# Graph layer: edge gathers, segment sums, row softmax, dense node update

A Trainium2 kernel in raw Bass, and a series of changes to it. Each change is traced through the code, then its result is given.

The kernel walks 25000 edges in `NS` = 25 slots of `SE` = 1024, and the 100000 nodes in groups of the same size. A setup block loads and folds weights; later blocks gather endpoint rows into `GA` and `GB`, keep feature-major states in `XS` and `XD`, form segment sums, softmax weights and node outputs. Two parities alternate: each has its own half of `GA`, `GB` and `XN`, its own `W[par]` buffers and four PSUM tensors starting at `P[4 * par]`. Every engine runs its own queue, and named semaphores such as `slot_free`, `gathered` and `ends_fm` order the queues against each other.

## The inputs

The reference program's inputs, by name, type and shape:

~~~text
x: float32 [100000, 64]
src: int32 [25000]
dst: int32 [25000]
edge_attr_2: float32 [25000, 2]
L0_gnn_proj_cosim: float32 [64, 64]
L0_gnn_W_ffn: float32 [64, 64]
L0_gnn_b_ffn: float32 [64]
L1_gnn_W_fc: float32 [64, 64]
L1_gnn_W_attn: float32 [1, 386]
L1_gnn_W_edge: float32 [2, 2]
L1_gnn_W_e2n: float32 [64, 2]
L1_gnn_W_m1: float32 [64, 64]
L1_gnn_W_m2: float32 [64, 64]
L2_gnn_W: float32 [64, 256]
L2_gnn_att_src: float32 [1, 4, 64]
L2_gnn_att_dst: float32 [1, 4, 64]
L2_gnn_bias: float32 [64]
L3_gnn_W1: float32 [128, 64]
L3_gnn_b1: float32 [64]
L3_gnn_W2: float32 [64, 64]
L3_gnn_b2: float32 [64]
~~~

## The kernel

This version passes the check below. Parts that the changes do not touch are left out, as marked.

~~~python
import numpy as np
from contextlib import ExitStack
from functools import partial
import concourse.bass as bass
from concourse import mybir
N, D, E = 100000, 64, 25000
SE = 1024
NS = (E + SE - 1) // SE
EP = NS * SE
LASTC = E - (NS - 1) * SE
HW = 512
NG = N // SE
RC = EP // 128
HEADS = 4
EPS = 1e-5
BIG = 3e38
FMAX = 3.4028234663852886e38
PARTS = 3
FAR = 1 << 20
F32, I32, U8, BF16 = mybir.dt.float32, mybir.dt.int32, mybir.dt.uint8, mybir.dt.bfloat16
A = mybir.AluOpType
ACT = mybir.ActivationFunctionType
AX = mybir.AxisListType.X
# ... lines 24 to 44 left out
def together(*parts):
    return lambda T, s, par, k: merge(*(part(T, s, par, k) for part in parts))
# ... lines 47 to 97 left out
def build(nc, a, out):
    ctx = ExitStack()
    with ctx:
        def sb(name, shape, dt=F32):
            return ctx.enter_context(nc.sbuf_tensor(name, shape, dt))
        def dram(name, shape, dt=F32):
            return nc.dram_tensor(name, shape, dt, kind="Internal").ap()
        class Sems:
            def __init__(self, prefix):
                self.prefix, self.made = prefix, {}
            def __call__(self, name):
                if name not in self.made:
                    self.made[name] = nc.alloc_semaphore(name=self.prefix + name)
# ... lines 111 to 119 left out
        XD = sb("XD", [128, NS * HW])
        XS = sb("XS", [128, NS * HW])
        SAME = sb("SAME", [128, NS * HW], U8)
        MORE = sb("MORE", [128, NS * HW], U8)
# ... lines 124 to 129 left out
        GA = sb("GA", [128, 2, HW])
        GB = sb("GB", [128, 2, HW])
        src_f = sb("src_f", [128, 8 * NS])
        count, equal, chunk = (sb(n, [128, 8 * NS]) for n in ("count", "equal", "chunk"))
        unit_row = sb("unit_row", [128, RC], BF16)
        step_up = sb("step_up", [128, 2, RC + 2], BF16)
        first_dst = sb("first_dst", [128, 1])
        cols = sb("cols", [128, 2, HW + 2], I32)
        src_wide = sb("src_wide", [128, SE], I32)
        NW = 9
        work = sb("work", [128, 2 * NW * HW])
        W = [[work[:, (par * NW + i) * HW:(par * NW + i + 1) * HW] for i in range(NW)] for par in range(2)]
        wk = W[0]
        XN = sb("XN", [128, 2, HW])
# ... lines 144 to 165 left out
        XNS = [XN[:, par, :] for par in range(2)]
        SMALL = [small[:, par, :] for par in range(2)]
        P = [ctx.enter_context(nc.psum_tensor(f"P{i}", [128, HW], F32)) for i in range(8)]
        BN = [[P[4 * par][:, :], P[4 * par + 2][:, :], P[4 * par + 3][:, :]] for par in range(2)]
        bff, relub, bias2, b1, b2, eps_t, eps_2 = (vec[:, i:i + 1] for i in (0, 1, 2, 4, 5, 6, 7))
        SRC = [XN[:, :, :].rearrange("p a c -> p (a c)").bitcast(I32), src_wide[:, :]]
# ... lines 172 to 182 left out
        ends = sb("ends", [128, 2 * HEADS])
        carry = cols[0:HEADS, 0, 0:512].bitcast(F32)
        carry_in = sb("carry_in", [128, HEADS])
        def gather_ends(pool, s):
            for buf, look in ((GA, src_i), (GB, dst_i)):
                for j in range(8):
                    pool.indirect_dma_start(buf[:, s % 2, j * D:(j + 1) * D], None, a["x"],
                                            bass.IndirectOffsetOnAxis(ap=look[:, s * 8 + j:s * 8 + j + 1], axis=0)
                                            ).then_inc(SA(f"gathered{s % 2}"), 16)
        S, SA = Sems("su_"), Sems("a_")
        wl = XS[:, 1024:2048]
        wl2 = XS[:, 2048:3072]
        Wsb, Att, Wfc_n, Blk, Wed, We2, Wm, Asum = (wl[:, 0:256], wl[:, 256:768], wl[0:64, 768:896], wl[0:64, 900:906],
                                                    wl[0:2, 908:910], wl2[0:2, 0:64], wl2[:, 64:192], wl2[:, 192:320])
        Wmn = work[0:64, 2048:2304].rearrange("p (k c) -> p k c", k=2)
# ... lines 198 to 200 left out
        with nc.Block() as block:
# ... lines 202 to 204 left out
            def _(sp):
                def ld(dst, src):
                    sp.dma_start(dst, src).then_inc(S("load"), 16)
                    loads[0] += 16
                for t, name in ((src_i, "src_l"), (dst_i, "dst_l"), (seg_i, "next_l")):
                    sp.dma_start(t[:, :], a[name]).then_inc(S("index"), 16)
                sp.wait_ge(S("zero"), 1)
                for h in range(2):
                    lo, hi = h * 64, h * 64 + 64
                    ld(Wsb[lo:hi, :], a["w2l"])
                    for i, name in enumerate(["b_ffn", "bias2", "b1", "b2"]):
                        ld(vec[lo:hi, (0, 2, 4, 5)[i]:(0, 2, 4, 5)[i] + 1], a[name].rearrange("(p o) -> p o", o=1))
                    ld(Wfc_n[:, h * 64:h * 64 + 64], a["wfc"])
# ... lines 218 to 229 left out
                for i, t in enumerate([ident, center, total, fold, ones]):
                    ld(t[:, :], a["const"][:, i * 128:(i + 1) * 128])
                ld(work[0:PARTS * 2 * HEADS, 2560:2560 + (HEADS + 1) * 128], a["spread"])
                sp.wait_ge(S("load"), loads[0])
                sp.sem_inc(S("loaded"), 1)
                sp.wait_ge(S("fill"), 1)
                sp.dma_start(table[0][EP:2 * EP, :].rearrange("(p c) f -> p (c f)", p=128), XD[:, :]).then_inc(S("init"), 16)
                sp.wait_ge(S("init"), 16)
            @block.gpsimd
            def _(pool):
                pool.iota(row_i[:, :].rearrange("p (s j) -> p s j", j=8), [[SE, NS], [1, 8]], base=0,
                          channel_multiplier=8).then_inc(S("iota"), 1)
                pool.memset(XD[:, :], 0.0).then_inc(S("fill"), 1)
                pool.wait_ge(S("index_ready"), 1)
                for s in range(2):
                    gather_ends(pool, s)
            @block.vector
            def _(dve):
                step = [0]
                def link(ins):
                    step[0] += 1
                    ins.then_inc(S("dve"), 1)
                    dve.wait_ge(S("dve"), step[0])
                for t in [proj, wffn, wfc, w1s, w2, eprj, *wh]:
                    dve.memset(t[:, :], 0.0)
                for t in [one_l, two_l, car]:
                    dve.memset(t[:, :], 0.0)
                link(dve.memset(W1a, 0.0))
                dve.nop().then_inc(S("blocks_zero"), 1)
                dve.memset(stat[:, :, :], 0.0)
                dve.memset(before, 0)
                dve.memset(eps_2, EPS * EPS)
                dve.memset(unit_row[:, :], 1.0)
                dve.memset(step_up[:, 0, RC:RC + 1], 1.0)
                dve.memset(step_up[:, 1, RC:RC + 1], 0.0)
                link(dve.memset(eps_t, EPS))
                dve.nop().then_inc(S("zero"), 1)
                dve.wait_ge(S("index"), 48)
                link(dve.tensor_tensor(t_i[:, :], dst_i[:, :], seg_i[:, :], A.is_equal))
                link(dve.scalar_tensor_tensor(seg_i[:, :], t_i[:, :], float(FAR), dst_i[:, :], A.mult, A.add))
                link(dve.tensor_scalar(dst_i[:, :], dst_i[:, :], float(N - 1), None, A.min))
                dve.nop().then_inc(S("index_ready"), 1)
                dve.wait_ge(S("loaded"), 1)
                dve.wait_ge(S("block_load"), 16 * 20)
                dve.wait_ge(S("iota"), 1)
                dve.tensor_copy(spread[:, :], work[0:PARTS * 2 * HEADS, 2560:2560 + (HEADS + 1) * 128])
                link(dve.tensor_copy(src_f[:, :].rearrange("p (s h q) -> p s h q", h=2, q=4),
                                     src_i[:, :].rearrange("p (s q h) -> p s h q", h=2, q=4)))
                link(dve.tensor_tensor(grow, row_neg[:, :].bitcast(I32), before, A.subtract))
# ... lines 279 to 305 left out
                link(dve.tensor_tensor(w1d[:, :], W1a, w1s[:, :], A.subtract))
                dve.nop().then_inc(S("folded"), 1)
                dve.wait_ge(S("pe"), 1)
                link(dve.tensor_copy(CW, P[0][:, 0:128]))
# ... lines 310 to 315 left out
                for k in range(2):
                    link(dve.tensor_copy(grad[:, k:k + 3:2], P[3][:, 4 + 2 * k:6 + 2 * k]))
                dve.nop().then_inc(S("cw"), 1)
                dve.wait_ge(S("pe"), 2)
                link(dve.tensor_copy(chain[:, :], P[4][:, 0:128]))
# ... lines 321 to 324 left out
            def _(pe):
                pe.wait_ge(S("folded"), 1)
                pe.matmul(P[0][:, 0:128], center[:, :], IW, start=True, stop=True)
                pe.matmul(P[1][:, 0:6], Wfc_n, Blk, start=True, stop=True)
                for h in range(2):
                    pe.matmul(P[2][64 * h:64 * h + 2, 0:64], Wed, We2, start=True, stop=True)
                    pe.matmul(P[2][64 * h:64 * h + 2, 64:65], Wed, we_t, start=True, stop=True)
                for k in range(2):
                    last = pe.matmul(P[3][:, 4 + 2 * k:6 + 2 * k], Wmn[:, k, :], Blk[:, 1 + k:5 + k:3], start=True, stop=True)
                last.then_inc(S("pe"), 1)
                pe.wait_ge(S("cw"), 1)
                pe.transpose(P[5][:, 0:128], CW, ident[:, :]).then_inc(S("pet"), 1)
                pe.wait_ge(S("cwt"), 1)
                pe.matmul(P[4][:, 0:128], wk[0][:, 0:128], center[:, :], start=True, stop=True).then_inc(S("pe"), 1)
            @block.scalar
            def _(act):
                act.wait_ge(S("blocks_zero"), 1)
                for lo in (0, 64):
                    for t, name in blocks:
                        act.dma_start(t[lo:lo + 64, lo:lo + 64], a[name]).then_inc(S("block_load"), 16)
                    for k in range(HEADS):
                        act.dma_start(wh[k][lo:lo + 64, lo:lo + 64], a["w2l"][:, k * D:(k + 1) * D]).then_inc(S("block_load"), 16)
                act.wait_ge(S("pet"), 1)
                act.activation(wk[0][:, 0:128], P[5][:, 0:128], ACT.Copy).then_inc(S("cwt"), 1)
        S.done()
        def at(t, s):
            return t[:, bass.ds(s * HW, HW)]
        def rows_of(t, first):
            return t[bass.ds(first, SE), :].rearrange("(p j) f -> p (j f)", p=128)
        def gather_rounds(pool, S, look, table_k):
            for s in range(NS):
                par = s % 2
                pool.wait_ge(S(f"slot_free{par}"), s // 2 + 1)
                for j in range(8):
                    pool.indirect_dma_start(GA[:, par, j * D:(j + 1) * D], None, table_k,
                                            bass.IndirectOffsetOnAxis(ap=look[:, s * 8 + j:s * 8 + j + 1], axis=0)
                                            ).then_inc(S(f"gathered{par}"), 16)
        def transpose4(pe, dst, src):
            for q in range(4):
                ins = pe.transpose(dst[:, q * 128:(q + 1) * 128], src[:, q * 128:(q + 1) * 128], ident[:, :])
            return ins
# ... lines 366 to 376 left out
        def norm_pe(pe, T, s, par, k, far=False):
            yield 0
            pe.wait_ge(T("u"), k)
            for q in range(4):
                ins = pe.matmul(norm_bank(par, far)[:, q * 128:(q + 1) * 128], W[par][4][:, q * 128:(q + 1) * 128], center[:, :],
                                start=True, stop=True)
            ins.then_inc(T("centred"), 1)
        def back_pe(pe, T, s, par, k):
            yield 0
# ... lines 386 to 424 left out
        BACK = [W[0][5], W[1][5]]
        def pass_back(dve, S, run=None):
# ... lines 427 to 430 left out
            def body(s, par, k, n):
                dve.wait_ge(S(f"back_free{par}"), k)
                settle(dve, S("settled"))
                B = BACK[par]
# ... lines 435 to 451 left out
        def keep_back(act, S, s, par, n):
            act.wait_ge(S("back_carry0"), n)
            act.activation(at(XD, (NS - 1) - s), BACK[par], ACT.Copy).then_inc(S(f"back_free{par}"), 1)
        def zero_carry(dve, S, value=0.0):
            dve.memset(car[:, :], value).then_inc(S("carry_start"), 1)
            dve.wait_ge(S("carry_start"), 1)
# ... lines 458 to 463 left out
        def dense_pe(pe, T, par, k, b):
            VT = W[par][0]
            yield b
            pe.wait_ge(T("vt"), k)
            if not (isinstance(k, int) and k == 1):
                pe.wait_ge(T("y0"), k - 1)
            for w, p in ((center, BN[par][1]), (chain, BN[par][2])):
                for q in range(4):
                    ins = pe.matmul(p[:, q * 128:(q + 1) * 128], VT[:, q * 128:(q + 1) * 128], w[:, :], start=True, stop=True)
                ins.then_inc(T("dense_mm"), 1)
        def dense_square(act, T, par, k, b):
            yield b
# ... lines 476 to 481 left out
        def biased(dve, T, par, k):
            Y = W[par][2]
# ... lines 484 to 487 left out
        def node_load(sp, T, par, k, first):
            yield 0
            sp.wait_ge(T("xn_free"), k)
            sp.dma_start(XNS[par], rows_of(a["x"], first)).then_inc(T("xn"), 16)
        def node_store(sp, T, par, k, first):
            yield 6
            sp.wait_ge(T("out_ready"), k)
            sp.dma_start(rows_of(out, first), W[par][3]).then_inc(T("out_stored"), 16)
        def node_pe(pe, T, n, par, k):
            yield 0
            pe.wait_ge(T("xn"), k * 16)
            transpose4(pe, BN[par][0], XNS[par]).then_inc(T("xt"), 1)
            pe.wait_ge(T("xt"), k)
            pe.sem_inc(T("xn_free"), 1)
            yield from dense_pe(pe, T, par, k, 2)
        def node_act1(act, T, n, par, k):
            yield 1
            act.wait_ge(T("xt"), k)
            act.activation(W[par][0], BN[par][0], ACT.Identity, bias=relub).then_inc(T("vt"), 1)
            yield from dense_square(act, T, par, k, 3)
        def node_act2(act, T, n, par, k):
            yield 1
            act.wait_ge(T("ss1"), k)
            double_root(act, T, par, 2, 0, "sd1")
        def node_act3(act, T, n, par, k):
            yield 0
            act.wait_ge(T("y"), k)
# ... lines 515 to 517 left out
            double_root(act, T, par, 5, 4, "sd2")
        def node_dve2(dve, T, n, par, k):
            yield from dense_sum(dve, T, par, k, 0)
            yield 2
# ... lines 522 to 524 left out
            biased(dve, T, par, k)
        def node_dve3(dve, T, n, par, k):
            yield 1
            dve.wait_ge(T("sq2"), k)
# ... lines 529 to 535 left out
        NODES = 2 * NS
        def is_node(n, base):
            return not isinstance(n, int) or base + n <= NG
        def is_last(n, base):
            return isinstance(n, int) and base + n == NG
        def first_of(n, base):
            return N - SE if is_last(n, base) else (n + base) * SE
        def only(base, *stages):
            def of_node(stage):
                return lambda T, n, par, k: stage(T, n, par, k) if is_node(n, base) else None
            return [stage and of_node(stage) for stage in stages]
        def nodes_sync(sp, S, base, *owns):
            def load(T, n, par, k):
                yield from node_load(sp, T, par, k, first_of(n, base))
            def store(T, n, par, k):
                if is_last(n, base):
                    yield 6
                    sp.wait_ge(S(f"out_stored{1 - par}"), 16 * ((n + 1) // 2 + 1))
                yield from node_store(sp, T, par, k, first_of(n, base))
            for par in range(2):
                sp.sem_inc(S(f"out_stored{par}"), 16)
            paced(sp, S, only(base, load, None, None, store), owns)
            count = min(NODES, NG + 1 - base)
            for par in range(2):
                sp.wait_ge(S(f"out_stored{par}"), 16 * ((count + 1 - par) // 2 + 1))
        def nodes_tensor(pe, S, base, *owns):
            for par in range(2):
                pe.sem_inc(S(f"xn_free{par}"), 1)
            paced(pe, S, only(base, None, partial(node_pe, pe)), owns)
        def nodes_scalar(act, S, base, *owns):
            paced(act, S, only(base, None, partial(node_act1, act), partial(node_act2, act), partial(node_act3, act)), owns)
        def nodes_vector(dve, S, base, *owns):
            paced(dve, S, only(base, None, None, partial(node_dve2, dve), partial(node_dve3, dve)), owns)
        def softmax_rows(block, S, logits, weights, K, slope, own):
            view = lambda i: work[:, i * 1024:i * 1024 + K * RC].rearrange("p (h c) -> p h c", h=K)
            L, T, R, X = (view(i) for i in range(4))
            LO, XO = (g[:, :, :].rearrange("p a c -> p (a c)")[:, 0:K * RC].rearrange("p (h c) -> p h c", h=K) for g in (GA, GB))
# ... lines 573 to 576 left out
            def _(sp):
                for t, lo in ((L, 0), (T, K), (LO, 2 * K)) if own else ((L, 0),):
                    for h in range(K):
                        src = logits[lo + h, :] if own else logits
                        sp.dma_start(t[:, h, :], src.rearrange("(p c) -> p c", p=128)).then_inc(S("load"), 16)
                sp.wait_ge(S("weights"), 1)
                for part in range(PARTS):
                    for h in range(K):
                        sp.dma_start(weights[part * K + h, :].rearrange("(p c) -> p c", p=128),
                                     half[part][:, h * RC:(h + 1) * RC]).then_inc(S("store"), 16)
                sp.wait_ge(S("store"), 16 * K * PARTS)
            rounds = [0]
            @block.vector
            def _(dve):
                step = [0]
                def link(ins):
                    step[0] += 1
                    ins.then_inc(S("dve"), 1)
                    dve.wait_ge(S("dve"), step[0])
                def scan(src, dst, mask, op0, op1, start, down=False):
# ... lines 597 to 604 left out
                    link(dve.tensor_copy(ends[:, HEADS:HEADS + K], red[:, 0:1].to_broadcast([128, K])))
                    dve.nop().then_inc(S("ends"), 1)
                    dve.wait_ge(S("ends_row"), r)
                    link(dve.tensor_copy(carry[0:K, 0:256], P[0][0:K, 0:256]))
# ... lines 609 to 616 left out
                def spread(t, dst):
                    link(dve.tensor_tensor(t, t, all_(row_last), A.mult))
                    scan(t, dst, row_more, A.mult, A.add, 0.0, down=True)
                dve.wait_ge(S("load"), 16 * K * (1 + 2 * own))
                if own:
                    link(dve.tensor_tensor(L, L, T, A.add))
# ... lines 623 to 631 left out
                link(dve.tensor_tensor(L, L, R, A.subtract))
                dve.nop().then_inc(S("shifted"), 1)
                dve.wait_ge(S("exp"), 1 + own)
                scan(X, T, row_same, A.mult, A.add, 0.0)
# ... lines 636 to 642 left out
                for part in range(PARTS):
                    link(dve.tensor_copy(half[part], flat if part == 0 else rest))
                    if part < PARTS - 1:
                        link(dve.tensor_tensor(rest, flat if part == 0 else rest, half[part], A.subtract))
                dve.nop().then_inc(S("weights"), 1)
            @block.scalar
            def _(act):
                act.wait_ge(S("shifted"), 1)
                act.activation(X, L, ACT.Exp).then_inc(S("exp"), 1)
                if own:
                    act.activation(XO, LO, ACT.Exp).then_inc(S("exp"), 1)
            @block.tensor
            def _(pe):
                for r, down in enumerate((False, True, False, True)):
                    pe.wait_ge(S("ends"), r + 1)
                    pe.transpose(P[0][0:K, 0:128], ends[:, 0:K], ident[:, :])
                    pe.transpose(P[0][0:K, 128:256], ends[:, HEADS:HEADS + K], ident[:, :]).then_inc(S("ends_row"), 1)
                    pe.wait_ge(S("carry"), r + 1)
                    src = carry[0:K, 257:385] if down else carry[0:K, 256:384]
                    pe.transpose(P[1][:, 0:K], src, ident[0:K, 0:K]).then_inc(S("carry_in"), 1)
        with nc.Block() as block:
            @block.gpsimd
            def _(pool):
                for s in range(2, NS):
                    pool.wait_ge(SA(f"slot_free{s % 2}"), s // 2)
                    gather_ends(pool, s)
            ends_bank = lambda par, side: P[4 * par + side][:, :]
            block_of = lambda par, q: P[4 * par + q // 2][:, q % 2 * 256:q % 2 * 256 + RC + 1]
            steps = lambda par: W[par][8].bitcast(BF16)
            @block.tensor
            def _(pe):
                def edge(T, s, par, k):
                    first = isinstance(k, int) and k == 1
                    yield 0
                    pe.wait_ge(T("gathered"), k * 256)
                    if not first:
                        pe.wait_ge(T("ranked"), 2 * k - 2)
                    transpose4(pe, ends_bank(par, 0), GA[:, par, :])
                    transpose4(pe, ends_bank(par, 1), GB[:, par, :]).then_inc(T("ends_fm"), 1)
                    dense = dense_pe(pe, T, par, k, 2)
                    yield next(dense)
# ... lines 684 to 691 left out
                def lookup(T, s, par, k):
# ... lines 693 to 695 left out
                    for h in range(2):
                        if h == 1:
                            yield 3
                            pe.wait_ge(T("ranked"), 2 * k - 1)
                        for q in range(4):
                            for part in range(2):
                                ins = pe.matmul(block_of(par, q), steps(par)[:, h * HW + q * 128:h * HW + (q + 1) * 128],
                                                step_up[:, part, 0:RC + 1], start=(part == 0), stop=(part == 1))
                        ins.then_inc(T("blocks"), 1)
                pipelined(pe, SA, None, edge, lookup)
            @block.scalar
            def _(act):
                def edge(T, s, par, k):
                    bank = ends_bank(par, 0), ends_bank(par, 1)
                    hi, n_cols = (64, LASTC) if isinstance(s, int) and s == NS - 1 else (128, HW)
                    yield 1
                    act.wait_ge(T("ends_fm"), k)
                    act.activation(at(XS, s), bank[0], ACT.Copy)
                    act.activation(at(XD, s), bank[1], ACT.Copy).then_inc(T("ends"), 1)
                    act.activation(W[par][0], bank[0], ACT.Identity, bias=relub).then_inc(T("vt"), 1)
                    act.activation(W[par][1][0:hi, 0:n_cols], bank[0][0:hi, 0:n_cols], ACT.Square,
                                   accum_out=stat[0:hi, 0, bass.ds(s, 1)]).then_inc(T("sum_s"), 1)
                    act.wait_ge(T("sum_s"), k)
                    act.activation(W[par][1][0:hi, 0:n_cols], bank[1][0:hi, 0:n_cols], ACT.Square,
                                   accum_out=stat[0:hi, 1, bass.ds(s, 1)]).then_inc(T("sum_d"), 1)
                    act.wait_ge(T("sum_d"), k)
                    yield from dense_square(act, T, par, k, 3)
                    yield 6
                    act.wait_ge(T("x_em"), k)
                    act.wait_ge(T("stored"), 16 * k)
                    act.activation(W[par][6], bank[1], ACT.Copy).then_inc(T("emb"), 1)
                def norms(T, s, par, k):
                    yield 1
                    act.wait_ge(T("ss1"), k)
# ... lines 730 to 734 left out
                    yield 5
                    act.wait_ge(T("ss2"), k)
                    root(act, T, par, 5, 4, "sd2")
                pipelined(act, SA, None, edge, norms)
            @block.vector
            def _(dve):
                zero_carry(dve, SA)
# ... lines 742 to 744 left out
                def edge(T, s, par, k):
                    V, F = W[par][8], W[par][7]
# ... lines 747 to 753 left out
                    dve.wait_ge(T("ends"), k)
                    dve.tensor_tensor(V, at(XS, s), at(XD, s), A.subtract).then_inc(T("v"), 1)
                    dve.wait_ge(T("v"), k)
                    seg_scan(dve, T, k, V, F, at(SAME, s), A.mult, A.add)
                def norms(T, s, par, k):
                    yield from dense_sum(dve, T, par, k, 0)
                    yield 2
# ... lines 761 to 774 left out
                    dve.tensor_tensor(rows(W[par][5]), rows(W[par][2]), per_row(sm(par, 5)), A.mult).then_inc(T("out_ready"), 1)
                def lookup(T, s, par, k):
                    yield 0
                    dve.wait_ge(T("src_wide"), 16 * k)
# ... lines 779 to 823 left out
        SB = Sems("b_")
# ... lines 825 to 828 left out
                def link(ins):
                    step[0] += 1
                    ins.then_inc(SB("dve"), 1)
                    dve.wait_ge(SB("dve"), step[0])
# ... lines 833 to 861 left out
            def _(pe):
                pe.wait_ge(SB("sums"), 1)
                pe.matmul(P[0][:, 0:2], ones[:, :], red[:, 0:2], start=True, stop=True).then_inc(SB("all"), 1)
            @block.scalar
            def _(act):
                act.wait_ge(SB("all"), 1)
                act.activation(red[:, 2:4], P[0][:, 0:2], ACT.Sqrt).then_inc(SB("norms"), 1)
        SB.done()
        S0 = Sems("c_")
        with nc.Block() as block:
            @block.gpsimd
            def _(pool):
                gather_rounds(pool, S0, look_i, table[0])
            @block.vector
            def _(dve):
# ... lines 877 to 882 left out
                def sums(T, s, par, k):
                    V, F = W[par][8], W[par][7]
# ... lines 885 to 896 left out
            def _(pe):
# ... lines 898 to 907 left out
                def sums(T, s, par, k):
                    bank = P[4 * par][:, :]
                    yield 0
                    pe.wait_ge(T("gathered"), k * 128)
                    transpose4(pe, bank, GA[:, par, :]).then_inc(T("sums_fm"), 1)
                    pe.wait_ge(T("sums_fm"), k)
                    pe.sem_inc(T("slot_free"), 1)
# ... lines 915 to 919 left out
            def _(act):
                def gate(T, s, par, k):
                    yield 2
                    act.wait_ge(T("cos"), k)
                    act.activation(W[par][1], P[4 * par + 1][:, :], ACT.Relu, scale=inv_scale).then_inc(T("relu"), 1)
                    yield 5
                    act.wait_ge(T("clipped"), k)
                    act.activation(W[par][2], W[par][2], ACT.Exp).then_inc(T("gate"), 1)
                def sums(T, s, par, k):
                    yield 3
                    act.wait_ge(T("ffn_mm"), k)
                    act.activation(W[par][3], P[4 * par][:, :], ACT.Relu, bias=bff).then_inc(T("ffn"), 1)
                pipelined(act, S0, gate, sums, partial(norm_act, act))
            @block.sync
            def _(sp):
                storing(sp, S0)
                pipelined(sp, S0, None, None, lambda T, s, par, k: store_table(sp, T, table[1], s, par, k, 6))
                all_stored(sp, S0)
        S0.done()
        S1 = Sems("d_")
        with nc.Block() as block:
            @block.gpsimd
            def _(pool):
                gather_rounds(pool, S1, look_i, table[1])
            @block.vector
            def _(dve):
                pass_back(dve, S1, lambda stage: nodes_vector(dve, S1, 0, (2, stage)))
            @block.tensor
            def _(pe):
                for par in range(2):
                    pe.sem_inc(S1(f"slot_free{par}"), 1)
                    pe.sem_inc(S1(f"fm_kept{par}"), 1)
                def states(T, s, par, k):
                    yield 3
                    pe.wait_ge(S1(f"gathered{par}"), k * 128)
                    pe.wait_ge(S1(f"fm_kept{par}"), k)
                    transpose4(pe, P[4 * par + 1], GA[:, par, :]).then_inc(S1(f"fm{par}"), 1)
                    pe.wait_ge(S1(f"fm{par}"), k)
                    pe.sem_inc(S1(f"slot_free{par}"), 1)
                nodes_tensor(pe, S1, 0, (2, states))
            @block.scalar
            def _(act):
                def states(T, s, par, k):
                    yield 2
                    r_ = (NS - 1) - s
                    act.wait_ge(S1("back_carry0"), 2 * k - 1 + par)
                    hi, c = (64, LASTC) if isinstance(s, int) and s == 0 else (128, HW)
                    act.activation(W[par][8][0:hi, 0:c], BACK[par][0:hi, 0:c], ACT.Copy, accum_out=stat[0:hi, 3, bass.ds(r_, 1)])
                    act.activation(at(XD, r_), BACK[par], ACT.Copy).then_inc(S1(f"back_free{par}"), 1)
                    yield 5
                    act.wait_ge(S1(f"fm{par}"), k)
                    hi, c = (64, LASTC) if isinstance(s, int) and s == NS - 1 else (128, HW)
                    bank = P[4 * par + 1]
                    act.activation(W[par][7][0:hi, 0:c], bank[0:hi, 0:c], ACT.Copy, accum_out=stat[0:hi, 2, bass.ds(s, 1)])
                    act.activation(at(XS, s), bank[:, :], ACT.Copy).then_inc(S1(f"fm_kept{par}"), 1)
                nodes_scalar(act, S1, 0, (2, states))
            @block.sync
            def _(sp):
                nodes_sync(sp, S1, 0)
        S1.done()
        def load_attributes(sp, T, s, par):
            for h in range(2):
                sp.dma_start(W[par][1][64 * h:64 * h + 2, :], a["attr"][:, bass.ds(s * SE + h * HW, HW)]).then_inc(T("eat"), 16)
        def load_weights(sp, T, w, par, s):
            for h in range(2):
                sp.dma_start(weight_rows[par][h:2 * w.shape[0]:2, :], w[:, bass.ds(s * SE + h * HW, HW)]).then_inc(T("weights"), 16)
        S2 = Sems("e_")
        with nc.Block() as block:
            @block.vector
            def _(dve):
                step = [0]
                def link(ins):
                    step[0] += 1
                    ins.then_inc(S2("dve"), 1)
                    dve.wait_ge(S2("dve"), step[0])
                for par in range(2):
# ... lines 996 to 1005 left out
                def stream(s, par, k):
                    T = of(S2, par)
# ... lines 1008 to 1036 left out
            def _(pool):
                pool.memset(small[:, 0, 0:4:2], 0.5).then_inc(S2("exponents"), 1)
                pool.memset(small[:, 0, 1:4:2], 1.0 / 3.0).then_inc(S2("exponents"), 1)
                pool.wait_ge(S2("exponents"), 2)
                pool.wait_ge(S2("abs"), 1)
                pool.tensor_tensor(red[:, 24:28], red[:, 12:16], small[:, 0, 0:4], A.pow).then_inc(S2("root"), 1)
            @block.tensor
            def _(pe):
# ... lines 1045 to 1049 left out
                def stream(s, par, k):
                    T = of(S2, par)
# ... lines 1052 to 1070 left out
            def _(act):
                def stream(s, par, k):
                    T = of(S2, par)
                    hi, c = (64, LASTC) if isinstance(s, int) else (128, HW)
                    yield 1
                    act.wait_ge(T("z"), 2 * k)
                    for side, mu in enumerate((mu_s, mu_d)):
                        act.activation(W[par][3 + side][0:hi, 0:c], P[4 * par + side][0:hi, 0:c], ACT.Square, bias=mu[0:hi, :],
                                       accum_out=stat[0:hi, 4 + 2 * side, bass.ds(s, 1)]).then_inc(T(f"square{side}"), 1)
                    yield 2
                    act.wait_ge(T("logit"), k)
                    act.wait_ge(T("row_free"), k)
                    act.activation(W[par][2][0:2, :], P[4 * par + 2][0:2, :], ACT.Copy).then_inc(T("row"), 1)
                pairs(act, stream)
            @block.sync
            def _(sp):
                for par in range(2):
                    sp.sem_inc(S2(f"row_free{par}"), 1)
                def stream(s, par, k):
                    T = of(S2, par)
                    yield -1
                    sp.wait_ge(T("eat_free"), k)
                    load_attributes(sp, T, s, par)
                    yield 3
                    sp.wait_ge(T("row"), k)
                    sp.dma_start(logit1_d[bass.ds(s * SE, SE)].rearrange("(a c) -> a c", a=2), W[par][2][0:2, :]).then_inc(T("stored"), 16)
                    yield 5
                    sp.wait_ge(T("stored"), k * 16)
                    sp.sem_inc(T("row_free"), 1)
                pairs(sp, stream)
        S2.done()
        SF = Sems("f_")
# ... lines 1103 to 1106 left out
        with nc.Block() as block:
            @block.sync
            def _(sp):
                storing(sp, S3)
                def load(T, s, par, k):
                    yield 0
                    sp.wait_ge(T("in_free"), k)
                    load_attributes(sp, T, s, par)
                    load_weights(sp, T, weight1_d, par, s)
                pipelined(sp, S3, load, None, None, lambda T, s, par, k: store_table(sp, T, table[2], s, par, k, 6))
                all_stored(sp, S3)
            @block.tensor
            def _(pe):
                pe.wait_ge(S3("start"), 1)
                def message(T, s, par, k):
                    yield 0
                    pe.matmul(P[4 * par][:, :], wfc[:, :], at(XS, s), start=True, stop=False)
                    pe.wait_ge(T("eat"), k * 32)
                    pe.wait_ge(T("weights"), k * 32)
                    pe.matmul(P[4 * par + 1][:, :], spread_all, weight_rows[par][0:2 * PARTS, :], start=True, stop=True).then_inc(T("weights_fm"), 1)
                    pe.matmul(P[4 * par][:, :], eprj[:, :], W[par][1], start=False, stop=True).then_inc(T("message"), 1)
                pipelined(pe, S3, None, message, None, partial(norm_pe, pe), partial(back_pe, pe))
            @block.vector
            def _(dve):
# ... lines 1131 to 1144 left out
                def summed(T, s, par, k):
                    V, F = W[par][8], W[par][7]
# ... lines 1147 to 1152 left out
            def _(act):
                def message(T, s, par, k):
                    yield 1
                    act.wait_ge(T("weights_fm"), k)
                    act.activation(W[par][0], P[4 * par + 1][:, :], ACT.Copy).then_inc(T("weights_kept"), 1)
                pipelined(act, S3, None, message, None, partial(norm_act, act))
        S3.done()
        S4 = Sems("h_")
        with nc.Block() as block:
            @block.gpsimd
            def _(pool):
                gather_rounds(pool, S4, look_i, table[2])
            @block.vector
            def _(dve):
                pass_back(dve, S4, lambda stage: nodes_vector(dve, S4, NODES, (2, stage)))
            @block.tensor
            def _(pe):
                for par in range(2):
                    pe.sem_inc(S4(f"slot_free{par}"), 1)
                    pe.sem_inc(S4(f"read{par}"), 1)
                def states(T, s, par, k):
                    yield 3
                    pe.wait_ge(S4(f"gathered{par}"), k * 128)
                    pe.wait_ge(S4(f"read{par}"), k)
                    transpose4(pe, P[4 * par + 1], GA[:, par, :]).then_inc(S4(f"fm{par}"), 1)
                    pe.wait_ge(S4(f"fm{par}"), k)
                    pe.sem_inc(S4(f"slot_free{par}"), 1)
                def logits(T, s, par, k):
                    yield 1
                    pe.wait_ge(S4(f"fm_kept{par}"), k)
                    pe.wait_ge(S4(f"back_free{par}"), k + 1)
                    pe.matmul(P[4 * par + 1][0:24, :], two_l[:, 0:24], at(XS, s), start=True, stop=False)
                    pe.matmul(P[4 * par + 1][0:24, :], two_l[:, 24:48], at(XD, (NS - 1) - s), start=False, stop=True).then_inc(S4(f"parts{par}"), 1)
                nodes_tensor(pe, S4, NODES, (2, states), (4, logits))
            @block.scalar
            def _(act):
                def states(T, s, par, k):
                    yield 2
                    keep_back(act, S4, s, par, 2 * k - 1 + par)
                    yield 5
                    act.wait_ge(S4(f"fm{par}"), k)
                    act.activation(at(XS, s), P[4 * par + 1][:, :], ACT.Copy).then_inc(S4(f"fm_kept{par}"), 1)
                def logits(T, s, par, k):
                    yield 3
                    act.wait_ge(S4(f"row_free{par}"), k)
                    act.wait_ge(S4(f"parts{par}"), k)
                    act.activation(W[par][7][0:24, :], P[4 * par + 1][0:24, :], ACT.Copy).then_inc(S4(f"read{par}"), 1)
                nodes_scalar(act, S4, NODES, (2, states), (4, logits))
            @block.sync
            def _(sp):
                for par in range(2):
                    sp.sem_inc(S4(f"row_free{par}"), 1)
                def logits(T, s, par, k):
                    yield 5
                    sp.wait_ge(S4(f"read{par}"), k + 1)
                    for h in range(2):
                        sp.dma_start(logit2_d[0:HEADS, bass.ds(s * SE + h * HW, HW)], W[par][7][h:8:2, :]).then_inc(S4(f"rows_stored{par}"), 16)
                        sp.dma_start(logit2_d[HEADS:3 * HEADS, bass.ds(((NS - 1) - s) * SE + h * HW, HW)], W[par][7][8 + h:24:2, :]).then_inc(S4(f"rows_stored{par}"), 16)
                def rows_free(T, s, par, k):
                    yield 0
                    sp.wait_ge(S4(f"rows_stored{par}"), k * 64)
                    sp.sem_inc(S4(f"row_free{par}"), 1)
                nodes_sync(sp, S4, NODES, (4, logits), (6, rows_free))
        S4.done()
        SI = Sems("i_")
# ... lines 1218 to 1221 left out
        WB = lambda par, g: P[4 * par + (3, 2, 3, 2)[g]][:, :]
        KEPT = lambda par, g: (XN, GB)[g % 2][:, par, :]
        with nc.Block() as block:
            @block.sync
            def _(sp):
                storing(sp, S5)
                def load(T, s, par, k):
                    yield 0
                    sp.wait_ge(T("weights_free"), k)
                    load_weights(sp, T, weight2_d, par, s)
                pipelined(sp, S5, load, None, None, lambda T, s, par, k: store_table(sp, T, table[3], s, par, k, 6))
                all_stored(sp, S5)
            @block.vector
            def _(dve):
                zero_carry(dve, S5)
                def message(T, s, par, k):
                    DIFF = W[par][8]
                    yield 0
                    dve.tensor_tensor(DIFF, at(XS, s), at(XD, s), A.subtract).then_inc(T("diff"), 1)
                    dve.wait_ge(T("diff"), k)
                    for g in range(HEADS):
# ... lines 1243 to 1245 left out
                def summed(T, s, par, k):
                    F = W[par][7]
# ... lines 1248 to 1282 left out
            def _(act):
                def kept(T, s, par, k):
                    base = HEADS * (k - 1)
                    for g in range(HEADS):
                        yield (1, 1, 4, 4)[g]
                        act.wait_ge(T("weights_fm"), base + g + 1)
                        if g >= 2:
                            act.wait_ge(T("scaled"), base + g - 1)
                        elif not (isinstance(k, int) and k < 2):
                            act.wait_ge(T("scaled"), base - 2 + g + 1)
                        act.activation(KEPT(par, g), WB(par, g), ACT.Copy).then_inc(T("weights_kept"), 1)
                pipelined(act, S5, None, kept, None, partial(norm_act, act, far=True))
# ... lines 1295 to 1298 left out
            def _(dve):
                pass_back(dve, S8)
            @block.scalar
            def _(act):
                supers(act, lambda s, par, k, n: keep_back(act, S8, s, par, n))
# ... lines 1304 to 1380 left out
            def _(act):
                def stream(T, s, par, k):
                    yield 1
                    act.wait_ge(T("fm"), k)
                    act.activation(W[par][1], P[4 * par][:, :], ACT.Copy).then_inc(T("fm_kept"), 1)
                    yield 3
                    act.wait_ge(T("hidden_mm"), k)
                    act.activation(W[par][2], P[4 * par + 1][:, :], ACT.Relu, bias=b1).then_inc(T("hidden"), 1)
                pipelined(act, S6, stream, partial(norm_act, act))
def kernel(**inputs):
# ... lines 1391 to 1421 left out
    for name, v in arrays.items():
        v = np.ascontiguousarray(v)
        given[f"in_{name}"] = v
        aps[name] = nc.dram_tensor(f"in_{name}", v.shape, mybir.dt.from_np(v.dtype), kind="ExternalInput").ap()
    out = nc.dram_tensor("out_x", [N, D], F32, kind="ExternalOutput").ap()
# ... lines 1427 to 1429 left out
~~~

## The check

Each version is built for the chip and then run in the instruction-level simulator with its race detector on. The run must end, and the outputs must be finite and agree with the reference within bounds. A version can fail by a data race (a PSUM bank conflict among them), a semaphore race, a deadlock, NaN or inf, wrong values, a read of memory that it has not written, or a refusal by the build. The simulator fills memory that was never written with NaN and refuses most reads of bytes that still belong to an earlier tile.

## Change 1, to the kernel above

~~~diff
--- before.py
+++ after.py
@@ -183,15 +183,9 @@
         ends = sb("ends", [128, 2 * HEADS])
         carry = cols[0:HEADS, 0, 0:512].bitcast(F32)
         carry_in = sb("carry_in", [128, HEADS])
-        def gather_ends(pool, s):
-            for buf, look in ((GA, src_i), (GB, dst_i)):
-                for j in range(8):
-                    pool.indirect_dma_start(buf[:, s % 2, j * D:(j + 1) * D], None, a["x"],
-                                            bass.IndirectOffsetOnAxis(ap=look[:, s * 8 + j:s * 8 + j + 1], axis=0)
-                                            ).then_inc(SA(f"gathered{s % 2}"), 16)
-        S, SA = Sems("su_"), Sems("a_")
-        wl = XS[:, 1024:2048]
-        wl2 = XS[:, 2048:3072]
+        S = Sems("su_")
+        wl = GA[:, :, :].rearrange("p a c -> p (a c)")
+        wl2 = GB[:, :, :].rearrange("p a c -> p (a c)")
         Wsb, Att, Wfc_n, Blk, Wed, We2, Wm, Asum = (wl[:, 0:256], wl[:, 256:768], wl[0:64, 768:896], wl[0:64, 900:906],
                                                     wl[0:2, 908:910], wl2[0:2, 0:64], wl2[:, 64:192], wl2[:, 192:320])
         Wmn = work[0:64, 2048:2304].rearrange("p (k c) -> p k c", k=2)
@@ -206,11 +200,13 @@
                 def ld(dst, src):
                     sp.dma_start(dst, src).then_inc(S("load"), 16)
                     loads[0] += 16
-                for t, name in ((src_i, "src_l"), (dst_i, "dst_l"), (seg_i, "next_l")):
-                    sp.dma_start(t[:, :], a[name]).then_inc(S("index"), 16)
                 sp.wait_ge(S("zero"), 1)
                 for h in range(2):
                     lo, hi = h * 64, h * 64 + 64
+                    for t, name in blocks:
+                        ld(t[lo:hi, lo:hi], a[name])
+                    for k in range(HEADS):
+                        ld(wh[k][lo:hi, lo:hi], a["w2l"][:, k * D:(k + 1) * D])
                     ld(Wsb[lo:hi, :], a["w2l"])
                     for i, name in enumerate(["b_ffn", "bias2", "b1", "b2"]):
                         ld(vec[lo:hi, (0, 2, 4, 5)[i]:(0, 2, 4, 5)[i] + 1], a[name].rearrange("(p o) -> p o", o=1))
@@ -230,6 +226,9 @@
                 for i, t in enumerate([ident, center, total, fold, ones]):
                     ld(t[:, :], a["const"][:, i * 128:(i + 1) * 128])
                 ld(work[0:PARTS * 2 * HEADS, 2560:2560 + (HEADS + 1) * 128], a["spread"])
+                ld(src_i[:, :], a["src_l"])
+                ld(dst_i[:, :], a["dst_l"])
+                ld(seg_i[:, :], a["next_l"])
                 sp.wait_ge(S("load"), loads[0])
                 sp.sem_inc(S("loaded"), 1)
                 sp.wait_ge(S("fill"), 1)
@@ -240,9 +239,6 @@
                 pool.iota(row_i[:, :].rearrange("p (s j) -> p s j", j=8), [[SE, NS], [1, 8]], base=0,
                           channel_multiplier=8).then_inc(S("iota"), 1)
                 pool.memset(XD[:, :], 0.0).then_inc(S("fill"), 1)
-                pool.wait_ge(S("index_ready"), 1)
-                for s in range(2):
-                    gather_ends(pool, s)
             @block.vector
             def _(dve):
                 step = [0]
@@ -264,15 +260,12 @@
                 dve.memset(step_up[:, 1, RC:RC + 1], 0.0)
                 link(dve.memset(eps_t, EPS))
                 dve.nop().then_inc(S("zero"), 1)
-                dve.wait_ge(S("index"), 48)
+                dve.wait_ge(S("loaded"), 1)
+                dve.wait_ge(S("iota"), 1)
+                dve.tensor_copy(spread[:, :], work[0:PARTS * 2 * HEADS, 2560:2560 + (HEADS + 1) * 128])
                 link(dve.tensor_tensor(t_i[:, :], dst_i[:, :], seg_i[:, :], A.is_equal))
                 link(dve.scalar_tensor_tensor(seg_i[:, :], t_i[:, :], float(FAR), dst_i[:, :], A.mult, A.add))
                 link(dve.tensor_scalar(dst_i[:, :], dst_i[:, :], float(N - 1), None, A.min))
-                dve.nop().then_inc(S("index_ready"), 1)
-                dve.wait_ge(S("loaded"), 1)
-                dve.wait_ge(S("block_load"), 16 * 20)
-                dve.wait_ge(S("iota"), 1)
-                dve.tensor_copy(spread[:, :], work[0:PARTS * 2 * HEADS, 2560:2560 + (HEADS + 1) * 128])
                 link(dve.tensor_copy(src_f[:, :].rearrange("p (s h q) -> p s h q", h=2, q=4),
                                      src_i[:, :].rearrange("p (s q h) -> p s h q", h=2, q=4)))
                 link(dve.tensor_tensor(grow, row_neg[:, :].bitcast(I32), before, A.subtract))
@@ -338,12 +331,6 @@
                 pe.matmul(P[4][:, 0:128], wk[0][:, 0:128], center[:, :], start=True, stop=True).then_inc(S("pe"), 1)
             @block.scalar
             def _(act):
-                act.wait_ge(S("blocks_zero"), 1)
-                for lo in (0, 64):
-                    for t, name in blocks:
-                        act.dma_start(t[lo:lo + 64, lo:lo + 64], a[name]).then_inc(S("block_load"), 16)
-                    for k in range(HEADS):
-                        act.dma_start(wh[k][lo:lo + 64, lo:lo + 64], a["w2l"][:, k * D:(k + 1) * D]).then_inc(S("block_load"), 16)
                 act.wait_ge(S("pet"), 1)
                 act.activation(wk[0][:, 0:128], P[5][:, 0:128], ACT.Copy).then_inc(S("cwt"), 1)
         S.done()
@@ -660,17 +647,25 @@
                     pe.wait_ge(S("carry"), r + 1)
                     src = carry[0:K, 257:385] if down else carry[0:K, 256:384]
                     pe.transpose(P[1][:, 0:K], src, ident[0:K, 0:K]).then_inc(S("carry_in"), 1)
+        SA = Sems("a_")
         with nc.Block() as block:
             @block.gpsimd
             def _(pool):
-                for s in range(2, NS):
-                    pool.wait_ge(SA(f"slot_free{s % 2}"), s // 2)
-                    gather_ends(pool, s)
+                for s in range(NS):
+                    par, k = s % 2, s // 2 + 1
+                    pool.wait_ge(SA(f"slot_free{par}"), k)
+                    for buf, look in ((GA, src_i), (GB, dst_i)):
+                        for j in range(8):
+                            pool.indirect_dma_start(buf[:, par, j * D:(j + 1) * D], None, a["x"],
+                                                    bass.IndirectOffsetOnAxis(ap=look[:, s * 8 + j:s * 8 + j + 1], axis=0)
+                                                    ).then_inc(SA(f"gathered{par}"), 16)
             ends_bank = lambda par, side: P[4 * par + side][:, :]
             block_of = lambda par, q: P[4 * par + q // 2][:, q % 2 * 256:q % 2 * 256 + RC + 1]
             steps = lambda par: W[par][8].bitcast(BF16)
             @block.tensor
             def _(pe):
+                for par in range(2):
+                    pe.sem_inc(SA(f"slot_free{par}"), 1)
                 def edge(T, s, par, k):
                     first = isinstance(k, int) and k == 1
                     yield 0
~~~

All setup loads move to the sync queue, the setup weights move from `XS` to `GA` and `GB`, and every endpoint gather now runs in the `SA` block. Two things are to be checked: whether the setup's last reads of `GA` and `GB` precede the first gathers into them, and whether `slot_free{par}` counts match the gather waits for every `s`.

The setup matmuls with `Wfc_n`, `Blk`, `Wed` and `We2` now read `GA` and `GB`, and end at `last.then_inc(S("pe"), 1)`. The Trainium skill's page "TensorE: Matmul & The Clock Gate" has matmuls complete in program order, so that count covers them all. The vector queue waits for it and raises `cw` after linked copies, with its fold behind it. The tensor queue passes `cw` and then `cwt` before the new `pe.sem_inc(SA(f"slot_free{par}"), 1)`, on which each parity's first gather waits. The setup reads end first.

The kernel above let `s` = 0 and 1 through without a `slot_free` wait and asked `s // 2` afterwards. The pool now asks `s // 2 + 1` for all 25 slots, and one new increment per parity raises every count by the same 1. Sixteen gathers of 16 give 256 per slot, as `pe.wait_ge(T("gathered"), k * 256)` expects.

The moved loads stand behind `sp.wait_ge(S("zero"), 1)`, and the vector queue reads the indices behind `dve.wait_ge(S("loaded"), 1)`. Its linked instructions on them precede `folded`, for which the tensor queue waits before `slot_free`, so the gathers find the indices ready without `index_ready`.

Verdict: it passes the check.

Result: the version passed the check.

## Change 2, on top of change 1

This one passes the check and is taken as given; later changes start from it.

~~~diff
--- before.py
+++ after.py
@@ -132,6 +132,7 @@
         src_f = sb("src_f", [128, 8 * NS])
         count, equal, chunk = (sb(n, [128, 8 * NS]) for n in ("count", "equal", "chunk"))
         unit_row = sb("unit_row", [128, RC], BF16)
+        unused = sb("unused", [128, RC], BF16)
         step_up = sb("step_up", [128, 2, RC + 2], BF16)
         first_dst = sb("first_dst", [128, 1])
         cols = sb("cols", [128, 2, HW + 2], I32)
@@ -250,9 +251,8 @@
                     dve.memset(t[:, :], 0.0)
                 for t in [one_l, two_l, car]:
                     dve.memset(t[:, :], 0.0)
-                link(dve.memset(W1a, 0.0))
-                dve.nop().then_inc(S("blocks_zero"), 1)
                 dve.memset(stat[:, :, :], 0.0)
+                dve.memset(W1a, 0.0)
                 dve.memset(before, 0)
                 dve.memset(eps_2, EPS * EPS)
                 dve.memset(unit_row[:, :], 1.0)
~~~

## Change 3, on top of change 2

~~~diff
--- before.py
+++ after.py
@@ -132,7 +132,6 @@
         src_f = sb("src_f", [128, 8 * NS])
         count, equal, chunk = (sb(n, [128, 8 * NS]) for n in ("count", "equal", "chunk"))
         unit_row = sb("unit_row", [128, RC], BF16)
-        unused = sb("unused", [128, RC], BF16)
         step_up = sb("step_up", [128, 2, RC + 2], BF16)
         first_dst = sb("first_dst", [128, 1])
         cols = sb("cols", [128, 2, HW + 2], I32)
@@ -184,9 +183,15 @@
         ends = sb("ends", [128, 2 * HEADS])
         carry = cols[0:HEADS, 0, 0:512].bitcast(F32)
         carry_in = sb("carry_in", [128, HEADS])
-        S = Sems("su_")
-        wl = GA[:, :, :].rearrange("p a c -> p (a c)")
-        wl2 = GB[:, :, :].rearrange("p a c -> p (a c)")
+        def gather_ends(pool, s):
+            for buf, look in ((GA, src_i), (GB, dst_i)):
+                for j in range(8):
+                    pool.indirect_dma_start(buf[:, s % 2, j * D:(j + 1) * D], None, a["x"],
+                                            bass.IndirectOffsetOnAxis(ap=look[:, s * 8 + j:s * 8 + j + 1], axis=0)
+                                            ).then_inc(SA(f"gathered{s % 2}"), 16)
+        S, SA = Sems("su_"), Sems("a_")
+        wl = XS[:, 1024:2048]
+        wl2 = XS[:, 2048:3072]
         Wsb, Att, Wfc_n, Blk, Wed, We2, Wm, Asum = (wl[:, 0:256], wl[:, 256:768], wl[0:64, 768:896], wl[0:64, 900:906],
                                                     wl[0:2, 908:910], wl2[0:2, 0:64], wl2[:, 64:192], wl2[:, 192:320])
         Wmn = work[0:64, 2048:2304].rearrange("p (k c) -> p k c", k=2)
~~~

The tensor `unused` is removed, `gather_ends` and an early `SA` are defined again, and `wl` and `wl2` become views of `XS` instead of `GA` and `GB`. Two things are to be checked: whether `XS[:, 1024:3072]` has no other writer until the setup weights are last read, and whether all uses of `SA` resolve to one set of semaphores despite its second creation.

With `HW` = 512, columns 1024 to 3071 of `XS` are `at(XS, s)` for `s` = 2 to 5. The scalar engine writes them in `edge` by `act.activation(at(XS, s), bank[0], ACT.Copy)`, behind `act.wait_ge(T("ends_fm"), k)`. The transposes that raise `ends_fm` follow the whole setup list in the tensor queue, and matmuls complete in program order, so the setup matmuls with `Wfc_n`, `Blk`, `Wed` and `We2` are complete by then. That list also waits for `folded` and `cw`, which the vector queue raises behind linked instructions, so its fold is complete too. The setup weights are read before slot 2 is written.

`Sems.__init__` stores a prefix and an empty `made`; a semaphore is allocated in `__call__`. The pool loop of the edge block issues its own `pool.indirect_dma_start`, and the new `gather_ends` is only a definition, so the early object allocates nothing. `SA = Sems("a_")` stands again right before that block. Its `slot_free`, `gathered` and `ends_fm` on pool, tensor and scalar queues therefore come from one object, each name allocated once.

Verdict: it passes the check.

Result: the version passed the check.

## Change 4, on top of change 2

~~~diff
--- before.py
+++ after.py
@@ -672,6 +672,7 @@
                     pe.wait_ge(T("gathered"), k * 256)
                     if not first:
                         pe.wait_ge(T("ranked"), 2 * k - 2)
+                        pe.wait_ge(T("chunk"), 2 * k - 2)
                     transpose4(pe, ends_bank(par, 0), GA[:, par, :])
                     transpose4(pe, ends_bank(par, 1), GB[:, par, :]).then_inc(T("ends_fm"), 1)
                     dense = dense_pe(pe, T, par, k, 2)
@@ -692,6 +693,7 @@
                         if h == 1:
                             yield 3
                             pe.wait_ge(T("ranked"), 2 * k - 1)
+                            pe.wait_ge(T("chunk"), 2 * k - 1)
                         for q in range(4):
                             for part in range(2):
                                 ins = pe.matmul(block_of(par, q), steps(par)[:, h * HW + q * 128:h * HW + (q + 1) * 128],
@@ -730,7 +732,15 @@
                     yield 5
                     act.wait_ge(T("ss2"), k)
                     root(act, T, par, 5, 4, "sd2")
-                pipelined(act, SA, None, edge, norms)
+                def lookup(T, s, par, k):
+                    for h in range(2):
+                        yield (2, 5)[h]
+                        act.wait_ge(T("blocks"), 2 * k - 1 + h)
+                        for pair in range(2):
+                            ins = act.activation(chunk[:, bass.ds(s * 8 + (h * 4 + pair * 2), 2)],
+                                                 P[4 * par + pair][:, RC:RC + 257:256], ACT.Copy)
+                        ins.then_inc(T("chunk"), 1)
+                pipelined(act, SA, None, edge, together(norms, lookup))
             @block.vector
             def _(dve):
                 zero_carry(dve, SA)
~~~

The scalar engine gains a `lookup` stage that copies columns of `P[4 * par + pair]` into `chunk`, and the tensor engine waits on its `chunk` semaphore. Two things are to be checked: whether its accesses to buffer `chunk` and those banks are ordered against the vector engine's `lookup`, and whether each `chunk` wait can be met without tensor work queued behind it.

Each `P` tensor is `[128, HW]` in F32, 2048 bytes per partition, one bank. The new scalar `lookup` waits for `blocks` alone, then reads `P[4 * par + pair][:, RC:RC + 257:256]`, columns 200 and 456 on all 128 partitions. Only the vector and scalar engines can read PSUM, and the scalar queue ran just `edge` and `norms` in the version it starts from; the vector `lookup`, which takes these blocks out of PSUM, stays in place. No printed line of the version it starts from uses a semaphore `chunk`, and the added waits on it are all in the tensor queue. Once the first half of slot 0 raises `blocks`, both engines may read `P[0]`, with nothing to order one before the other.

The Trainium skill's page "PSUM — Partial Sum Buffer" counts two reads of one bank and quadrant as a collision. The copies into the buffer `chunk` lack an order against the vector queue as well, but each begins with such a bank read.

The scalar queue raises `chunk` twice per `k`. The waits for `2 * k - 2` and `2 * k - 1` ask for the same halves as the `ranked` waits beside them, so they can be met. The unordered reads of `P[0]` are a race.

Verdict: it fails with a data race.

Result: the version failed with a data race.

~~~text
PsumBankConflict: PSUM bank conflict (core 0): DVE READ(P0) and the earlier Activation READ(P0) both use PSUM bank 0, partitions 0-31, and nothing orders them: the earlier instruction is Activation instruction #16 and engine DVE is only synchronized with Activation instructions through #12. Two engines may not access one 2048-byte PSUM bank within the same 32-partition quadrant at the same time, reads included and whether or not their bytes overlap (here partitions 0-127 on Activation and 0-127 on DVE): the bank is one single-ported RAM per partition and the hardware does not arbitrate. On trn2 the NEFF runs to completion and NRT reports TRAINIUM_NC_ERROR_TYPE_PSUM_COLLISION (NRT_EXEC_COMPLETED_WITH_ERR, code 1004), a colliding read can return corrupted data and a colliding Activation or DVE write is mostly dropped; measured for every pairing of a PE write, an Activation read or write and a DVE read or write in one block, clean across quadrants and across banks. Order the two with a semaphore wait, or put them on different banks. (neuron-cc's scheduler fences such pairs, in a pass concourse does not run; Tile serializes the accesses to each PSUM bank.)
[cut]
~~~
